# A change to a kernel

A Trainium2 kernel in raw Bass. Each change is traced through the code before it is run; then its result is given, and at the end why.

## The inputs

The reference program's inputs, by name, type and shape:

~~~text
x: float32 [64, 32, 512]
itok_B_3_7: int32 [64]
itok_B_2_6: int32 [64]
L0_cond_weight: float32 [8, 512, 512]
L0_ffn_gate: float32 [8, 16]
L0_ffn_kernel: float32 [512, 512]
L0_ffn_bias: float32 [512]
L0_ffn_lora_A: float32 [16, 32, 512]
L0_ffn_lora_B: float32 [16, 512, 32]
L0_ffn_lora_A_shared: float32 [32, 512]
L0_ffn_lora_B_shared: float32 [512, 32]
L1_cond_W_gate: float32 [1376, 512]
L1_cond_W_up: float32 [1376, 512]
L1_cond_W_down: float32 [512, 1376]
L1_cond_A_gate: float32 [1, 16, 16, 512]
L1_cond_B_gate: float32 [1, 16, 1376, 16]
L1_cond_A_up: float32 [1, 16, 16, 512]
L1_cond_B_up: float32 [1, 16, 1376, 16]
L1_cond_A_down: float32 [1, 16, 16, 1376]
L1_cond_B_down: float32 [1, 16, 512, 16]
L1_ffn_W: float32 [512, 512]
L1_ffn_b: float32 [512]
L1_ffn_A: float32 [64, 512]
L1_ffn_B: float32 [512, 64]
L1_ffn_gate_w: float32 [4, 512]
L1_ffn_gate_b: float32 [4]
~~~

## The kernel

This version passes the check below. Parts that the changes do not touch are left out, as marked.

~~~python
from contextlib import ExitStack
import numpy as np
import concourse.bass as bass
from concourse import mybir
F32 = mybir.dt.float32
F32R = mybir.dt.float32r
I32 = mybir.dt.int32
U32 = mybir.dt.uint32
ACT = mybir.ActivationFunctionType
ALU = mybir.AluOpType
AX = mybir.AxisListType
P = 128
ITEMS, ITEM_T, D = 64, 32, 512
TOKENS = ITEMS * ITEM_T
C = D // P
N_COND = 8
GROUPS, N_LORA, RANK0 = 8, 16, 32
BI = 4
BT = BI * ITEM_T
NBLK = (ITEMS + N_COND * (BI - 1)) // BI
SLOTS = NBLK * BI
F = 1376
NF = -(-F // P)
N_ADP, RANK1 = 16, 16
GI = P // RANK1
GT = GI * ITEM_T
RANKS = (8, 16, 32, 64)
RMAX = RANKS[-1]
NR = len(RANKS)
RS = RMAX + NR
LINKS = 9 + NR
TB = 512
NTB = TOKENS // TB
NGT = TB // GT
# ... lines 35 to 38 left out
W_EVERY = TOKENS // BT // N_COND
# ... lines 40 to 44 left out
HALF = P // 2
# ... lines 46 to 62 left out
def constants():
# ... lines 64 to 85 left out
    slot = p % HALF // RANK1
# ... lines 87 to 92 left out
    put("chunk_row", np.arange(NF)[None] * N_ADP * RANK1 + p % RANK1)
    put("fix_row", np.concatenate([3 * (p % RANK1) + p // HALF, 3 * (p % RANK1) + 2], 1))
    return c
def two_layers(nc, a, out):
    with ExitStack() as ctx:
        base = -(-nc.sbuf_base // LINE) * LINE
        top = {"at": base}
        def sb(name, shape, dt, at=None):
            size = 4 * int(np.prod(shape[1:]))
            if at is None:
                at = top["at"]
                top["at"] = at + -(-size // 32) * 32
            return nc.alloc_sbuf_tensor_at(name, list(shape), dt, offset=at)
# ... lines 106 to 117 left out
        k_hi, k_lo = pair("kern", [P, C, D])
        kfold = sb("kfold", [P, C, D], F32, at=k_at)
        kraw = sb("kraw", [P, C, D], F32, at=k_at + 4 * C * D)
# ... lines 121 to 138 left out
        tok1 = sb("tok1", [P, SUB, D], F32, at=h0_at)
        bd_hi, bd_lo = pair("bd", [P, NGT, D], at=h0_at)
        s1_at = top["at"]
        ra_raw = sb("ra_raw", [P, C, RS], F32)
        ra_lo = sb("ra_lo", [P, C, RS], F32R, at=s1_at)
# ... lines 144 to 150 stand in the diff
        cand = sb("cand", [P, NBIN, N_ADP], F32, at=s1_at + 8 * NBIN * N_ADP)
        at_b = {"at": s1_at}
        def small(name, shape, dt=F32):
            size = 4 * int(np.prod(shape[1:]))
            at = at_b["at"]
# ... lines 156 to 189 left out
        gate_v = sb("gate_v", [P, 4, GROUPS], F32)
# ... lines 191 to 195 left out
        idx_s = sb("idx_s", [P, NBLK], U32)
# ... lines 197 to 235 left out
        idx_x = sb("idx_x", [P, AHEAD], U32)
        sent = sb("sent", [P, AHEAD], U32)
# ... lines 238 to 276 left out
        fix_a = sb("fix_a", [P, NGT, D], F32)
        fix_b = sb("fix_b", [P, NGT, D], F32)
# ... lines 279 to 282 left out
        gu_hi, gu_lo = pair("gu", [P, 2, 2 * D])
        htb_hi, htb_lo = pair("htb", [P, C, TB], at=gu_at)
        at_hi, at_lo = pair("at", [P, NGT, D])
        assert top["at"] == w_at + 3 * slot_bytes
        gu_raw = sb("gu_raw", [P, 2 * D], F32)
# ... lines 288 to 293 stand in the diff
        tm = sb("tm", [P, 2, TB], F32)
        mexp = sb("mexp", [P, SUB, RMAX], F32, at=tm_at)
        td_at = top["at"]
        td_hi, td_lo = pair("td", [P, TB])
        r64_hi, r64_lo = pair("r64", [P, TB], at=td_at)
# ... lines 299 to 304 stand in the diff
        psG = psum("psG", [P, TB])
        psU = psum("psU", [P, TB])
        psX = psum("psX", [P, TB])
        H0_BANK = (psX, psT, psG, psU)
        A_BANK = (psG, psU)
        X_BANK = (psX, psG, psT)
        HT0 = ((ht0_hi, ht0_lo), (ht1_hi, ht1_lo))
        HT2 = ((hta_hi, hta_lo), (htb_hi, htb_lo))
        TOK = (tok0, tok1)
        def cst(name, rows=P):
            return const[0:rows, CONST_AT[name]:CONST_AT[name] + CONST_W[name]]
        def sixteen(rows=P):
# ... lines 317 to 322 stand in the diff
            ids1_f sel1_ps onehot1_s count1_ps perm1_s pos1_ps item1_ready mask1_ready idx_tab_ready x_all_in
            gsel_f sh_hi_s g_hi_s la_hi_s la_lo_s lb_hi_s lb_lo_s sh_lo_s g_lo_s
            kern_ps kfold_s kern_f kern_hi kern_lo aeff_ps beff_ps aeff_done beff_even beff_odd
            w_hi_s w_lo_s xs_hi xs_lo c_ps c_out0 c_out1 c_st0 c_st1 c_st2 c_st3
# ... lines 327 to 333 stand in the diff
        S = {n: sem(n) for n in names}
        block = ctx.enter_context(nc.Block())
        def value(eng, count):
            return count if isinstance(count, int) else eng.to_reg(count)
        def alone(eng):
            eng.wait_ge(S["const_in"], 16)
        def last(fc, before=0):
            return isinstance(fc, int) and fc == NF - 1 - before
        def chunks(eng, body, head, tail):
            rounds = (NF - head - tail) // UNROLL
            for fc in range(head):
                body(fc, fc // 2, fc % 2)
            with eng.Fori(0, rounds) as i:
                for k in range(head, head + UNROLL):
                    body(UNROLL * i + k, UNROLL // 2 * i + k // 2, k % 2)
            for fc in range(head + UNROLL * rounds, NF):
                body(fc, fc // 2, fc % 2)
        def item_cols(eng, b):
            _, at = nc.values_load_multi_w_load_instructions(item_at[0:1, b * BI:b * BI + BI], engines=[eng.engine],
                                                             min_val=0, max_val=TOKENS - ITEM_T)
            return at
        def block_cols(eng, t, part=range(TB // BT)):
            cols = []
            for q in part:
                b = TB // BT * t + q
                _, at = nc.values_load_multi_w_load_instructions(item1_at[0:1, b * BI:b * BI + BI], engines=[eng.engine],
# ... lines 360 to 368 stand in the diff
            eng.wait_ge(S["c_ps"], blocks)
        def scattered(eng):
            for ring in range(RING):
                eng.wait_ge(S[f"c_st{ring}"], 16 * len(range(ring, NBLK, RING)))
        def ae_of(t):
            return a_eff[:, :, t * R2:t * R2 + R2].unsqueeze(2).broadcast_to([P, C, 2, R2])
        def doubled(ae):
            return ae[:].rearrange("p c (k n) -> p c k n", k=2)
        def tokens_of(t):
            return slice(t * TB, t * TB + TB)
        @block.sync
        def _(sp):
# ... lines 381 to 388 left out
            def load_w(k):
                e = sp.value_load(w_order[0:1, k:k + 1], min_val=0, max_val=N_COND - 1)
                sp.dma_start(w_raw[:, k, :], a["cond_w"][bass.ds(e, 1), :, :].rearrange("e p n -> (e p) n")
                             ).then_inc(S[f"w_in{k}"], 16)
            sp.wait_ge(S["order_ready"], 1)
            load_w(0)
            sp.wait_ge(S["xg_sent"], 1)
            load_x(2)
# ... lines 397 to 411 stand in the diff
            sp.dma_start(const[ITEMS:P, wide], a["const"][ITEMS:P, wide]).then_inc(S["small_in"], 16)
            sp.wait_ge(S["kern_f"], 1)
            sp.dma_start(lora_a[:], a["lora_a"]).then_inc(S["lora_a_in"], 16)
            multiplied(sp, 16)
            sp.dma_start(lora_b[:], a["lora_b"]).then_inc(S["lora_b_in"], 16)
            multiplied(sp)
# ... lines 418 to 423 left out
            def load_gu(fc, n):
                sp.wait_ge(S["gu_hi_s"], n)
                sp.wait_ge(S["gu_lo_s"], n)
                sp.dma_start(gu_raw[:], a["gu"][bass.ds(fc, 1), :, :].rearrange("f p n -> (f p) n")
                             ).then_inc(S["gu_in"], 16)
            load_h0(0)
            load_h0(1)
            load_gu(0, 0)
            load_h0(2)
# ... lines 433 to 439 stand in the diff
                sp.dma_start(rb_raw[0:RMAX], a["rb"]).then_inc(S["late_in"], 16)
                sp.dma_start(rb_raw[RMAX:2 * RMAX], a["rb"]).then_inc(S["late_in"], 16)
            def body(t):
                def load(fc, j, par):
                    n = NF * t + fc
                    if not last(fc):
                        load_gu(fc + 1, n + 1)
                    sp.wait_ge(S["dn_hi_s"], n)
                    sp.wait_ge(S["dn_lo_s"], n)
                    sp.dma_start(dn_raw[:], a["dn"][bass.ds(fc, 1), :, :].rearrange("f p n -> (f p) n")
                                 ).then_inc(S["dn_in"], 16)
                chunks(sp, load, 2, 1)
                if t < NTB - 1:
                    load_gu(0, NF * t + NF)
# ... lines 454 to 463 left out
        def _(pool):
            def low(dst, x, hi, s):
                pool.tensor_tensor(dst, x, hi, ALU.subtract).then_inc(s, 1)
            def scatter(b):
                ring = b % RING
                pool.indirect_dma_start(h0_dram, bass.IndirectOffsetOnAxis(idx_s[:, b:b + 1], 0), h0[:, ring, :], None
                                        ).then_inc(S[f"c_st{ring}"], 16)
            pool.wait_ge(S["idx_x_ready"], 1)
            for b in range(AHEAD):
                pool.indirect_dma_start(h0[:, b, :], None, a["x"], bass.IndirectOffsetOnAxis(idx_x[:, b:b + 1], 0)
                                        ).then_inc(S[f"xg_in{b}"], 16)
                if b == 1:
                    pool.tensor_copy(sent[:], idx_x[:]).then_inc(S["xg_sent"], 1)
            pool.wait_ge(S["idx_ready"], 1)
            for b in range(NBLK):
# ... lines 479 to 485 stand in the diff
                pool.wait_ge(S["bd_lo_s"], t)
                for k, dst in enumerate((fix_a, fix_b)):
                    for g in range(NGT):
# ... lines 489 to 534 stand in the diff
                body(t)
        @block.scalar
        def _(act):
            def high(dst, x, s, n=1):
                act.activation(dst, x, ACT.Copy).then_inc(s, n)
# ... lines 540 to 544 left out
            high(sh_r[:], sh[:], S["sh_hi_s"])
# ... lines 546 to 548 left out
            def high_w(e):
                act.wait_ge(S[f"w_in{e}"], 16)
                high(w_hi[:, e, :], w_raw[:, e, :], S["w_hi_s"])
            def high_xg(b):
                act.wait_ge(S["xg_ps"], b + 1)
                high(xs_hi[:, b].rearrange("p c j n -> p (c j n)"), X_BANK[b][:], S["xs_hi"], BI)
            def high_xs(b):
                at = item_cols(act, b)
                act.wait_ge(S["c_ps"], b - AHEAD + 1)
                for j in range(BI):
                    high(xs_hi[:, b % AHEAD, :, j, :], x_all[:, :, bass.ds(at[j], ITEM_T)], S["xs_hi"])
# ... lines 560 to 564 left out
            def high_w0(c):
                high(w_hi[:, 0, c * D:c * D + D], w_raw[:, 0, c * D:c * D + D], S["w_hi_s"])
# ... lines 567 to 579 left out
            for b in range(NBLK):
# ... lines 581 to 584 left out
                if b in SPLIT_AT:
                    high_w(SPLIT_AT[b])
                if b == NBLK - AHEAD:
                    act.wait_ge(S["lora_a_in"], 16)
                    multiplied(act, 16)
                    high(la_hi[:], lora_a[:], S["la_hi_s"])
            act.wait_ge(S["gsel_f"], 1)
            high(g_hi[:], gsel[:], S["g_hi_s"])
            multiplied(act)
            act.wait_ge(S["lora_b_in"], 16)
            high(lb_hi[:], lora_b[:], S["lb_hi_s"])
# ... lines 596 to 608 left out
            def high_h0(t):
                for c in range(C):
                    act.wait_ge(S["h0t_ps"], C * t + c + 1)
                    high(HT0[t % 2][0][:, c, :], H0_BANK[c][:], S["h0t_hi"])
            def high_gu(par, n, free):
                act.wait_ge(S["gu_in"], 16 * (n + 1))
                act.wait_ge(S["up_ps"], free)
                high(gu_hi[:, par, :], gu_raw[:], S["gu_hi_s"])
            def high_bu(par, gathers):
                act.wait_ge(S[f"ab_in{par}"], 16 * NGT * gathers)
                high(bu[:, par], ab[:, par, :, P:STAB], S["bu_hi_s"])
            def high_at(t):
                for g in range(NGT):
                    act.wait_ge(S["at_ps"], NGT * t + g + 1)
                    high(at_hi[:, g, :], A_BANK[g][:], S["at_hi_s"])
            high_h0(0)
            for t in range(NTB):
                act.wait_ge(S["t0_m"], t + 1)
                high(r64_hi[:], r64_a[:], S["t0_hi"])
                if t == 3:
                    act.wait_ge(S["item1_ready"], 1)
                    taken = block_cols(act, 0)
                if t < NTB - 1:
                    act.wait_ge(S["t0_ps"], t + 1)
                    high(doubled(ae_hi), ae_of(t + 1), S["ae_s"])
# ... lines 634 to 637 left out
                    high(be[0:R2], b_eff[:, t + 1, :], S["be_s"])
            def high_x1(t, at):
                act.wait_ge(S["x1_f"], C * NTB)
                act.wait_ge(S["up_ps"], NF * t)
                for j, col in enumerate(at):
                    i = j * ITEM_T
                    high(x1_hi[:, :, i:i + ITEM_T], x_all[:, :, bass.ds(col, ITEM_T)], S["x1_hi_s"])
            def high_tg(t, k):
                act.wait_ge(S["tg_m"], 4 * t + 2 * k + 2)
                high(tg_hi[:, k, :], tm[:, k, :], S["tg_hi_s"])
            def put_h(t, at):
                act.wait_ge(S["h_ps"], C * t + 2)
                for j, col in enumerate(at):
                    i = j * ITEM_T
                    act.activation(h_all[:, 0:2, bass.ds(col, ITEM_T)], psD[:, 0:2, i:i + ITEM_T], ACT.Copy
# ... lines 653 to 656 left out
            high_x1(0, taken)
# ... lines 658 to 661 left out
            def body(t):
                taken, placed = [], []
                def step(fc, j, par):
                    n = NF * t + fc
                    first = isinstance(fc, int) and fc == 0
                    if not first and not last(fc):
                        high_gu(1 - par, n + 1, n)
# ... lines 669 to 685 stand in the diff
                    act.wait_ge(S["act_f_s"], n + 1)
                    high(act_hi[:, par, :], act_f[:], S["act_hi_s"])
                    if first:
# ... lines 689 to 699 stand in the diff
                act.wait_ge(S["td_m"], t + 1)
                high(td_hi[:], tm[:, 1, :], S["td_hi_s"])
                if t < NTB - 1:
                    high_gu(0, NF * t + NF, NF * t + NF)
                    high_bu(0, (NF // 2 + 1) * (t + 1) + 1)
                    high_tg(t + 1, 0)
                    high_tg(t + 1, 1)
                    high_gu(1, NF * t + NF + 1, NF * t + NF)
                    high_bu(1, NF // 2 * (t + 1) + 1)
                put_h(t, placed)
            for t in range(NTB):
                body(t)
            def high_h(t):
                act.wait_ge(S["lin_ps"], max(t - 1, 0))
                for c in range(C):
                    if t == 0:
                        act.wait_ge(S[f"h_out{c // 2}"], ITEMS)
                    high(HT2[t % 2][0][:, c, :], h_all[:, c, tokens_of(t)], S["h_hi_s"])
            high_h(0)
            high_h(1)
            for t in range(NTB):
                act.wait_ge(S["r_ps"], t + 1)
                act.activation(scores[RMAX:RS, :], psX[RMAX:RS, :], ACT.Identity,
                               bias=bias[RMAX:RS, 2 * C:2 * C + 1]).then_inc(S["r_sb"], 1)
                act.activation(scores[0:RMAX, :], psX[0:RMAX, :], ACT.Copy).then_inc(S["r_sb"], 1)
# ... lines 725 to 727 left out
                high(r64_hi[:], r64[:], S["xa_hi"])
# ... lines 729 to 731 left out
        def _(dve):
            def low(dst, x, hi, s):
                dve.tensor_tensor(dst, x, hi, ALU.subtract).then_inc(s, 1)
# ... lines 735 to 750 left out
            then(dve.tensor_tensor(over[:], psX[0:ITEMS, N_COND:2 * N_COND].unsqueeze(2)
                                   .broadcast_to([ITEMS, N_COND, ITEMS // BI]),
                                   cst("fours", ITEMS).unsqueeze(1).broadcast_to([ITEMS, N_COND, ITEMS // BI]),
                                   ALU.is_gt))
            then(dve.tensor_reduce(nblk[:], over[:], AX.X, ALU.add))
            then(dve.scalar_tensor_tensor(out=key[:], in0=nblk[:], scalar=-1.0, in1=cst("adapter_eighth", ITEMS),
                                          op0=ALU.mult, op1=ALU.add))
            then(dve.tensor_tensor(ahead[:], key[:].unsqueeze(1).broadcast_to(square),
                                   key[:].unsqueeze(2).broadcast_to(square), ALU.is_lt))
# ... lines 760 to 793 left out
            dve.tensor_scalar(item_at[:], psT[0:1, 0:SLOTS], float(ITEM_T), None, ALU.mult).then_inc(S["item_ready"], 1)
# ... lines 795 to 813 left out
            def fill_bins():
# ... lines 815 to 817 left out
                then(dve.scalar_tensor_tensor(out=cand[:], in0=far[:], scalar=FAR,
                                              in1=upto[:, 0].unsqueeze(1).broadcast_to(across),
                                              op0=ALU.mult, op1=ALU.add))
                both(dve.tensor_reduce(least[:], cand[:], AX.X, ALU.min),
                     dve.tensor_tensor(step_z[:], upto[:, 1], below[:, 0], ALU.subtract))
                both(dve.tensor_tensor(short[:], least[:], upto[:, 1], ALU.subtract),
                     dve.scalar_tensor_tensor(out=step_h[:], in0=miss[:, 1], scalar=0.0, in1=step_z[:],
                                              op0=ALU.is_gt, op1=ALU.mult))
                both(dve.scalar_tensor_tensor(out=short_h[:], in0=miss[:, 1], scalar=0.0, in1=short[:],
                                              op0=ALU.is_gt, op1=ALU.mult),
                     dve.tensor_tensor(from_z[:], below[:, 0], step_h[:], ALU.add))
                then(dve.tensor_tensor(room[:], miss[:, 0], short_h[:], ALU.add))
            def find_fillers():
                then(dve.tensor_tensor(far[:], upto[:, 1].unsqueeze(1).broadcast_to(across),
                                       from_z[:].unsqueeze(2).broadcast_to(across), ALU.is_le))
                both(dve.tensor_tensor(cand[:], far[:], upto[:, 1].unsqueeze(1).broadcast_to(across), ALU.mult),
# ... lines 834 to 838 left out
            def rank_items():
                then(dve.tensor_tensor(qm[:], rank1[:], room[0:ITEMS], ALU.add))
                then(dve.tensor_tensor(qo[:], qm[:], onehot1[:], ALU.mult))
# ... lines 842 to 844 left out
            def place_fillers():
                then(dve.scalar_tensor_tensor(out=past[:], in0=first4[0:ITEMS], scalar=rank_m[:], in1=fills[:],
                                              op0=ALU.is_le, op1=ALU.mult))
                both(dve.scalar_tensor_tensor(out=hit[:], in0=end4[0:ITEMS], scalar=rank_m[:], in1=past[:],
                                              op0=ALU.is_gt, op1=ALU.mult),
                     dve.tensor_tensor(moved[:], cst("bin_end", ITEMS), end4[0:ITEMS], ALU.subtract))
                both(dve.tensor_tensor(hit_at[:], hit[:], moved[:], ALU.mult),
                     dve.scalar_tensor_tensor(out=own_at[:], in0=room[0:ITEMS], scalar=float(BI),
                                              in1=cst("bin_end", ITEMS), op0=ALU.add, op1=ALU.subtract))
                then(dve.tensor_tensor(own_in[:], own_at[:], onehot1[:], ALU.mult))
            def place_items():
                then(dve.scalar_tensor_tensor(out=there[:], in0=own_in[:], scalar=is_own[:], in1=hit_at[:],
                                              op0=ALU.mult, op1=ALU.subtract))
                both(dve.tensor_reduce(less[:], there[:], AX.X, ALU.add),
                     dve.tensor_scalar(is_fill[:], is_own[:], -1.0, 1.0, ALU.mult, ALU.add))
# ... lines 860 to 862 left out
                dve.tensor_scalar(perm1_f[:], perm1[:], is_fill[:], None, ALU.mult).then_inc(S["perm1_s"], 1)
            def item_places():
                dve.wait_ge(S["pos1_ps"], 1)
                dve.tensor_scalar(item1_at[:], psX[0:1, 0:ITEMS], float(ITEM_T), None, ALU.mult
                                  ).then_inc(S["item1_ready"], 1)
                then(dve.tensor_tensor(slot1[:], psX[:, ITEMS:2 * ITEMS], cst("half_slot"), ALU.add))
                dve.tensor_scalar(mask1[:], slot1[:], cst("slot_of_row"), 0.5, ALU.is_equal, ALU.mult
                                  ).then_inc(S["mask1_ready"], 1)
            def gather_rows():
                then(dve.tensor_scalar(row_f[:], filler[:], float(N_ADP - 1), None, ALU.min))
                then(dve.tensor_tensor(row_b[:], row_f[:], cst("fill_row"), ALU.mult))
                then(dve.tensor_tensor(row_g[:], row_b[:], cst("own_row"), ALU.add))
                then(dve.tensor_reduce(idx_base[:], row_g[:].rearrange("p (g k) -> p g k", k=2), AX.X, ALU.add))
                dve.tensor_tensor(idx_tab[:], idx_base[:].unsqueeze(2).broadcast_to([P, GROUPS, NF]),
                                  cst("chunk_row").unsqueeze(1).broadcast_to([P, GROUPS, NF]), ALU.add
                                  ).then_inc(S["idx_tab_ready"], 1)
# ... lines 879 to 884 stand in the diff
                then(dve.tensor_tensor(dummy[:], empty[:], cst("dummy"), ALU.mult))
                then(dve.tensor_tensor(item_s[:], item_g[:], dummy[:], ALU.add))
                then(dve.tensor_tensor(sel_s[:], item_s[:].rearrange("p (b j) -> p b j", j=BI),
                                       cst("quadrant").unsqueeze(1).broadcast_to([P, NBLK, BI]), ALU.mult))
                then(dve.tensor_reduce(row_s[:], sel_s[:], AX.X, ALU.add))
                dve.tensor_scalar(idx_s[:], row_s[:], float(ITEM_T), cst("row_in_item"), ALU.mult, ALU.add
                                  ).then_inc(S["idx_ready"], 1)
            def low_w(e):
                dve.wait_ge(S["w_hi_s"], split_w(e))
                low(w_lo[:, e, :], w_raw[:, e, :], w_hi[:, e, :], S["w_lo_s"])
# ... lines 895 to 898 left out
            def low_xs(b):
                at = item_cols(dve, b)
                for j in range(BI):
                    dve.wait_ge(S["xs_hi"], BI * b + j + 1)
                    low(xs_lo[:, b % AHEAD, :, j, :], x_all[:, :, bass.ds(at[j], ITEM_T)],
# ... lines 904 to 909 left out
            def low_w0(c):
                dve.wait_ge(S["w_hi_s"], c + 1)
                low(w_lo[:, 0, c * D:c * D + D], w_raw[:, 0, c * D:c * D + D], w_hi[:, 0, c * D:c * D + D], S["w_lo_s"])
# ... lines 913 to 921 left out
            for b in range(NBLK):
# ... lines 923 to 926 left out
                if b in SPLIT_AT:
                    low_w(SPLIT_AT[b])
                if b == 12:
                    dve.wait_ge(S["kraw_in"], 16)
                    dve.wait_ge(S["kfold_s"], C)
                    dve.tensor_tensor(kraw[:], kfold[:], kraw[:], ALU.add).then_inc(S["kern_f"], 1)
                if b == NBLK - AHEAD:
                    dve.wait_ge(S["gate_in"], 16)
                    dve.tensor_tensor(gsel[:].rearrange("p k (g r) -> p (k g) r", r=RANK0),
                                      cst("delta").unsqueeze(1).broadcast_to([P, 4 * GROUPS, RANK0]),
                                      gate_v[:].rearrange("p k g -> p (k g)").unsqueeze(2)
                                      .broadcast_to([P, 4 * GROUPS, RANK0]), ALU.mult).then_inc(S["gsel_f"], 1)
                    dve.wait_ge(S["la_hi_s"], 1)
                    low(la_lo[:], lora_a[:], la_hi[:], S["la_lo_s"])
                if b == NBLK - AHEAD + 1:
                    dve.wait_ge(S["g_hi_s"], 1)
                    low(g_lo[:], gsel[:], g_hi[:], S["g_lo_s"])
# ... lines 944 to 959 left out
            def first_layer(t):
# ... lines 961 to 966 left out
                dve.tensor_tensor(r64_a[:], psX[:], cst("group_mask"), ALU.mult).then_inc(S["t0_m"], 1)
# ... lines 968 to 997 left out
                if t == 2:
                    taken.extend(block_cols(dve, 0, (0, 1)))
                add(3)
            def low_at(t):
                for g in range(NGT):
                    dve.wait_ge(S["at_hi_s"], NGT * t + g + 1)
                    low(at_lo[:, g, :], A_BANK[g][:], at_hi[:, g, :], S["at_lo_s"])
            def low_bu(par, n):
                dve.wait_ge(S["bu_hi_s"], n + 1)
                low(bu[HALF:P, par], ab[HALF:P, par, :, P:STAB], bu[HALF:P, par], S["bu_lo_s"])
            taken = []
            for t in range(NTB):
                first_layer(t)
            def low_x1(t, at):
                for j, col in enumerate(at):
                    i = j * ITEM_T
                    dve.wait_ge(S["x1_hi_s"], TB // ITEM_T * t + j + 1)
                    low(x1_lo[:, :, i:i + ITEM_T], x_all[:, :, bass.ds(col, ITEM_T)], x1_hi[:, :, i:i + ITEM_T],
                        S["x1_lo_s"])
            def masked(dst, ps, r, t, s):
                items = TB // ITEM_T
                dve.tensor_tensor(dst.rearrange("p (i n) -> p i n", n=ITEM_T), ps.rearrange("p (i n) -> p i n", n=ITEM_T),
                                  mask1[r, t * items:t * items + items].unsqueeze(2)
                                  .broadcast_to([r.stop - r.start, items, ITEM_T]), ALU.mult).then_inc(s, 1)
            upper, lower = slice(0, HALF), slice(HALF, P)
            def mask_tg(t, k):
                dve.wait_ge(S["tg_ps"], t + 1)
                src = (upper, lower)[k]
                for half in (upper, lower):
                    masked(tm[half, k, :], psX[src, :], src, t, S["tg_m"])
            def low_tg(t, k):
                dve.wait_ge(S["tg_hi_s"], 2 * t + k + 1)
                low(tg_lo[:, k, :], tm[:, k, :], tg_hi[:, k, :], S["tg_lo_s"])
# ... lines 1031 to 1035 left out
            def put_h(t, at):
                dve.wait_ge(S["h_ps"], C * t + C)
                for j, col in enumerate(at):
                    i = j * ITEM_T
                    dve.tensor_copy(h_all[:, 2:4, bass.ds(col, ITEM_T)], psD[:, 2:4, i:i + ITEM_T]
                                    ).then_inc(S["h_out1"], 1)
            dve.wait_ge(S["x1_f"], C * NTB)
            low_x1(0, taken)
            dve.wait_ge(S["mask1_ready"], 1)
            open_tg(0)
            def body(t):
                taken, placed = [], []
                def step(fc, j, par):
# ... lines 1049 to 1061 stand in the diff
                    dve.tensor_tensor(act_f[:], psU[:], silu[:], ALU.mult).then_inc(S["act_f_s"], 1)
                    dve.wait_ge(S["act_hi_s"], n + 1)
# ... lines 1064 to 1080 stand in the diff
                dve.wait_ge(S["tg_lo_s"], 2 * (t + 1))
                masked(tm[:, 1, :], psT[:], slice(0, P), t, S["td_m"])
                if t < NTB - 1:
                    low_at(t + 1)
                dve.wait_ge(S["td_hi_s"], t + 1)
                low(td_lo[:], tm[:, 1, :], td_hi[:], S["td_lo_s"])
                if t < NTB - 1:
                    dve.wait_ge(S["td_lo_s"], t + 1)
                    open_tg(t + 1)
                    low_bu(0, NF * t + NF)
                put_h(t, placed)
            for t in range(NTB):
                body(t)
            def low_h(t):
                hi, lo = HT2[t % 2]
                for c in range(C):
                    dve.wait_ge(S["h_hi_s"], C * t + c + 1)
                    low(lo[:, c, :], h_all[:, c, tokens_of(t)], hi[:, c, :], S["h_lo_s"])
# ... lines 1099 to 1101 left out
            def second_layer(t):
# ... lines 1103 to 1118 left out
                link(dve.tensor_tensor(prob, e, soft[:, 5, :, 1:2].broadcast_to([P, SUB, NR]), ALU.mult))
                link(dve.tensor_reduce(soft[:, 6, :, 0], prob, AX.X, ALU.max))
                link(dve.reciprocal(soft[:, 6, :, 1], soft[:, 6, :, 0]))
                dve.tensor_tensor(soft[:, 7, :, 0], soft[:, 6, :, 0], soft[:, 6, :, 1], ALU.mult)
                link(dve.tensor_tensor(soft[:, 8], prob, soft[:, 6, :, 0:1].broadcast_to([P, SUB, NR]), ALU.is_ge))
                link(dve.tensor_scalar(soft[:, 9], soft[:, 8], -1.0, 1.0, ALU.mult, ALU.add))
                link(dve.tensor_copy(soft[:, 10, :, 0], soft[:, 7, :, 0]))
                for k in range(1, NR):
                    link(dve.tensor_tensor(soft[:, 10, :, k], soft[:, 10, :, k - 1], soft[:, 9, :, k - 1], ALU.mult))
# ... lines 1128 to 1130 left out
                for k, hi in enumerate(RANKS):
# ... lines 1132 to 1152 left out
        def _(pe):
            ident = cst("ident")
# ... lines 1155 to 1189 left out
            def turn_x(b):
# ... lines 1191 to 1193 left out
                for c in range(C):
                    mm = pe.transpose(X_BANK[b][:, c * P:c * P + P], h0[:, b, c * P:c * P + P], ident)
                mm.then_inc(S["xg_ps"], 1)
            def adapter(b):
                return pe.value_load(blk_w[0:1, b * BI:b * BI + 1], min_val=0, max_val=N_COND - 1)
            def cond(b, e):
                if b == 0:
                    pass
                elif b < W_EVERY * N_COND:
                    count = value(pe, e + C)
                    alone(pe)
                    pe.wait_ge(S["w_lo_s"], count)
                else:
                    pe.wait_ge(S["w_lo_s"], split_w(N_COND - 1))
# ... lines 1208 to 1213 left out
                for c in range(C):
# ... lines 1215 to 1220 left out
                    mm = pe.matmul(ps, xh, w[1], start=False, stop=c == C - 1)
                    if b == 0 and c == 1:
                        turn_x(1)
                mm.then_inc(S["c_ps"], 1)
# ... lines 1225 to 1235 left out
            for c in range(C):
                ps = (psG, psU)[c // 2][:, (c % 2) * 256:(c % 2) * 256 + 256]
                for k in range(4):
                    mm = product(ps, both(la_hi, la_lo, al, k, slice(c * P, c * P + P)),
                                 both(g_hi, g_lo, al, k, al), k == 0, k == 3)
                if c % 2:
                    mm.then_inc(S["aeff_ps"], 1)
# ... lines 1243 to 1245 left out
            for j in range(NTB // 2):
                for k in range(4):
                    mm = product(psD[:, j, :], both(g_hi, g_lo, al, k, slice(j * P, j * P + P)),
                                 both(lb_hi, lb_lo, al, k, al), k == 0, k == 3)
                mm.then_inc(S["beff_ps"], 1)
            pe.wait_ge(S["aeff_done"], 2)
            def turn_h0(t):
# ... lines 1253 to 1257 left out
                for c in range(C):
                    for s in range(SUB):
                        mm = pe.transpose(H0_BANK[c][:, s * P:s * P + P], TOK[t % 2][:, s, c * P:c * P + P], ident)
                    mm.then_inc(S["h0t_ps"], 1)
            turn_h0(0)
            def first_layer(t):
                hi, lo = HT0[t % 2]
                def kern(o):
# ... lines 1266 to 1278 left out
                for c in range(C):
                    pe.wait_ge(S["h0t_lo"], C * t + c + 1)
                    mm = product(psX[:], both(ae_hi, ae_lo, al, c, al), both(hi, lo, al, c, al), c == 0, c == C - 1)
                mm.then_inc(S["t0_ps"], 1)
                kern(0)
                if t == 2:
                    pe.wait_ge(S["t0_m"], t + 1)
                    pe.wait_ge(S["perm1_s"], 1)
                    pe.matmul(psX[:, 0:ITEMS], cst("item_no", ITEMS), perm1[:], start=True, stop=True)
                    pe.matmul(psX[:, ITEMS:2 * ITEMS], cst("ones", ITEMS), perm1_f[:], start=True, stop=True
                              ).then_inc(S["pos1_ps"], 1)
                kern(1)
# ... lines 1291 to 1298 left out
                kern(2)
                lora(2)
                kern(3)
                lora(3)
            def turn_a(t):
                pe.wait_ge(S["fix_in"], 64 * (t + 1))
                pe.wait_ge(S["silu_s"], NF * t)
                pe.wait_ge(S["act_f_s"], NF * t)
                for g in range(NGT):
                    for c in range(C):
                        mm = pe.transpose(A_BANK[g][:, c * P:c * P + P], fix_a[:, g, c * P:c * P + P], ident)
                    mm.then_inc(S["at_ps"], 1)
            for t in range(NTB):
                first_layer(t)
            def ranks(t):
                pe.wait_ge(S["t0_m"], NTB)
                pe.wait_ge(S["ad_lo_s"], NF * t)
                pe.wait_ge(S["at_lo_s"], NGT * (t + 1))
                for g in range(NGT):
                    cols = slice(g * GT, g * GT + GT)
                    pe.wait_ge(S["x1_lo_s"], TB // ITEM_T * t + GI * (g + 1))
                    for c in range(C):
                        mm = product(psX[:, cols], both(at_hi, at_lo, al, g, slice(c * P, c * P + P)),
                                     both(x1_hi, x1_lo, al, c, cols), g == 0 and c == 0, c == C - 1)
                mm.then_inc(S["tg_ps"], 1)
            ranks(0)
            def body(t):
                def down(par, n, opens, closes):
# ... lines 1327 to 1329 left out
                    for g in range(NGT):
                        cols = slice(g * GT, g * GT + GT)
                        mm = stacked(psT[:, cols], ad[:, par, g * P:g * P + P], act_hi[:, par, cols],
                                     act_lo[:, par, cols], opens and g == 0, closes)
                    mm.then_inc(S["td_ps"], 1)
                    pe.wait_ge(S["dn_lo_s"], n)
                    for o in range(C):
                        mm = product(psD[:, o, :], both(dn_hi, dn_lo, al, par, slice(o * P, o * P + P)),
                                     both(act_hi, act_lo, al, par, al), opens, False)
                    mm.then_inc(S["dn_ps"], 1)
                def step(fc, j, par):
                    n = NF * t + fc
                    first = isinstance(fc, int) and fc == 0
                    def turn_down():
# ... lines 1344 to 1352 stand in the diff
                            product(ps[:], both(gu_hi, gu_lo, al, par, slice(at, at + P)),
                                    both(x1_hi, x1_lo, al, c, al), c == 0, False)
                    pe.wait_ge(S["bu_hi_s"], n + 1)
                    if not first:
                        turn_down()
                    pe.wait_ge(S["gu_lo_s"], n + 1)
                    pe.wait_ge(S["silu_s"], n)
                    gate_or_up(0, psG)
                    if first:
                        turn_down()
                    pe.wait_ge(S["act_f_s"], n)
                    gate_or_up(1, psU)
                    if first:
                        pe.wait_ge(S["tg_lo_s"], 2 * t + 2)
                    pe.wait_ge(S["bu_lo_s"], n + 1)
                    for k, (ps, s) in enumerate(((psG, "gate_ps"), (psU, "up_ps"))):
                        for g in range(NGT):
                            cols = slice(g * GT, g * GT + GT)
                            mm = stacked(ps[:, cols], bu[:, par, g, k * P:k * P + P], tg_hi[:, k, cols],
                                         tg_lo[:, k, cols], False, True)
                        mm.then_inc(S[s], 1)
                    if isinstance(fc, int) and fc == 1:
                        pe.wait_ge(S["td_m"], t)
                        pe.wait_ge(S["h_out0"], TB // ITEM_T * t)
                        pe.wait_ge(S["h_out1"], TB // ITEM_T * t)
                    if not first:
                        down(1 - par, n, isinstance(fc, int) and fc == 1, False)
                chunks(pe, step, 2, 1)
                if t < NTB - 1:
                    turn_a(t + 1)
                down((NF - 1) % 2, NF * (t + 1), False, True)
# ... lines 1384 to 1388 left out
                for o in range(C):
                    for g in range(NGT):
                        cols = slice(g * GT, g * GT + GT)
                        mm = product(psD[:, o, cols], both(bd_hi, bd_lo, al, g, slice(o * P, o * P + P)),
                                     both(td_hi, td_lo, al, cols), False, True)
                    mm.then_inc(S["h_ps"], 1)
            for t in range(NTB):
                body(t)
            def routed(t):
                hi, lo = HT2[t % 2]
                pe.wait_ge(S["r_sb"], 2 * t)
                for c in range(C):
                    pe.wait_ge(S["h_lo_s"], C * t + c + 1)
                    mm = product(psX[0:RS, :], both(ra_hi, ra_lo, al, c, al), both(hi, lo, al, c, al),
                                 c == 0, c == C - 1)
                mm.then_inc(S["r_ps"], 1)
            def second_layer(t):
                hi, lo = HT2[t % 2]
                def linear(o):
                    if t:
                        pe.wait_ge(S["out_v"], C * (t - 1) + o + 1)
                    for c in range(C):
                        mm = product(psD[:, o, :], both(wf_hi, wf_lo, al, c, slice(o * P, o * P + P)),
# ... lines 1412 to 1415 left out
                for s in range(SUB):
                    mm = pe.transpose(psG[:, s * NR:(s + 1) * NR], scores[RMAX:RS, s * P:(s + 1) * P],
                                      ident[RMAX:RS, RMAX:RS])
                mm.then_inc(S["sc_ps"], 1)
# ... lines 1420 to 1423 left out
                for s in range(SUB):
                    pe.transpose(psU[0:RMAX, s * P:(s + 1) * P], mexp[:, s, :], ident).then_inc(S["mask_ps"], 1)
# ... lines 1426 to 1437 left out
def kernel(**inputs):
# ... lines 1439 to 1453 left out
    gate = v["L0_ffn_gate"].reshape(GROUPS, 4, N_LORA // 4)
# ... lines 1455 to 1457 left out
    ab = np.stack([
# ... lines 1459 to 1492 left out
~~~

## The check

Each version is built for the chip and then run in the instruction-level simulator with its race detector on. The run must end, and the outputs must be finite and agree with the reference within bounds. A version can fail by a data race, a semaphore race, a deadlock, NaN or inf, wrong values, a read of memory that it has not written, or a refusal by the build. The simulator fills memory that was never written with NaN and refuses most reads of bytes that still belong to an earlier tile.

## Change 1, to the kernel above

~~~diff
--- before.py
+++ after.py
@@ -144,7 +144,6 @@
         rb_raw = sb("rb_raw", [P, D], F32)
         idx_tab = sb("idx_tab", [P, GROUPS, NF], U32)
         idx_fix = sb("idx_fix", [P, GROUPS, 2], U32)
-        idx_row = sb("idx_row", [P, 2, NGT], U32)
         tri = sb("tri", [P, NBIN, N_ADP], F32, at=s1_at)
         pre = sb("pre", [P, 2, NBIN, N_ADP], F32, at=s1_at + 4 * NBIN * N_ADP)
         far = sb("far", [P, NBIN, N_ADP], F32, at=s1_at + 4 * NBIN * N_ADP)
@@ -288,6 +287,7 @@
         dn_raw = sb("dn_raw", [P, D], F32)
         dn_hi, dn_lo = pair("dn", [P, 2, D])
         ab = sb("ab", [P, 2, NGT, STAB], F32)
+        ad_raw = sb("ad_raw", [P, 2, P], F32)
         bu = sb("bu", [P, 2, NGT, 2 * P], F32R)
         ad = sb("ad", [P, 2, NGT * P], F32R)
         tm_at = top["at"]
@@ -299,6 +299,7 @@
         ra_hi = sb("ra_hi", [P, C, RS], F32R)
         rb = sb("rb", [2 * RMAX, D], F32R)
         soft = sb("soft", [P, 12, SUB, NR], F32)
+        idx_down = sb("idx_down", [P, NTB, NF], U32)
         assert top["at"] <= w_end
         psD = psum("psD", [P, 4, TB])
         psT = psum("psT", [P, TB])
@@ -317,6 +318,7 @@
             return [rows, NBIN, N_ADP]
         h0_dram = nc.dram_tensor("h0_scratch", [TOKENS + SLOTS * ITEM_T, D], F32, kind="Internal").ap()
         fix_rows = a["fix"].rearrange("n (k d) -> (n k) d", k=3)
+        a_rows = a["ab"].rearrange("n (k d) -> (n k) d", k=3)
         names = """ids0_in const_in ends_in shared_in idx_x_ready xg_sent xg_in0 xg_in1 xg_in2 xg_ps gate_in small_in ids1_in lora_a_in lora_b_in kraw_in late_in
             w_in0 w_in1 w_in2 w_in3 w_in4 w_in5 w_in6 w_in7
             ids_f sort_v perm_s item_w_s sort_ps1 sort_ps2 sort_ps3 order_ready item_ready blk_ready idx_ready
@@ -327,7 +329,7 @@
             wf_hi_s wf_lo_s
             h0_in0 h0_in1 h0t_ps h0t_hi h0t_lo ae_s be_s ae_l be_l t0_ps t0_m t0_hi t0_lo x1_ps x1_f x1_hi_s x1_lo_s
             fix_in at_ps at_hi_s at_lo_s tg_ps tg_m tg_hi_s tg_lo_s bd_hi_s bd_lo_s
-            idx_r gu_in dn_in ab_in0 ab_in1 gu_hi_s gu_lo_s bu_hi_s bu_lo_s dn_hi_s dn_lo_s
+            gu_in dn_in ab_in0 ab_in1 ad_in0 ad_in1 gu_hi_s gu_lo_s bu_hi_s bu_lo_s dn_hi_s dn_lo_s
             ad_ps ad_hi_s ad_lo_s gate_ps up_ps silu_s act_f_s act_hi_s act_lo_s td_ps dn_ps
             td_m td_hi_s td_lo_s h_ps h_out0 h_out1 h_hi_s h_lo_s r_ps r_sb sc_ps sc_v exp_s soft_v mexp_s mask_ps
             xa_m xa_hi xa_lo lin_ps out_ps out_v out_st""".split()
@@ -360,9 +362,15 @@
                                                                  min_val=0, max_val=TOKENS - ITEM_T)
                 cols += at
             return cols
+        def columns(eng, fc, t, taken, placed):
+            for k, part in enumerate(((0, 1), (2, 3))):
+                if last(fc, 3 - k) and t < NTB - 1:
+                    taken.extend(block_cols(eng, t + 1, part))
+                if last(fc, 1 - k):
+                    placed.extend(block_cols(eng, t, part))
         def split_w(e):
             return C + e
-        SPLIT_AT = {max(W_EVERY * (k - 2), k - 1): k for k in range(1, N_COND)}
+        SPLIT_AT = {11 * (k - 1) // 4: k for k in range(1, N_COND)}
         def evacuated(eng, b):
             eng.wait_ge(S[f"c_out{b % 2}"], b // 2 + 1)
         def multiplied(eng, blocks=NBLK):
@@ -397,15 +405,17 @@
             load_x(3)
             load_w(1)
             load_w(2)
-            sp.dma_start(kraw[:], a["kern"]).then_inc(S["kraw_in"], 16)
-            sp.dma_start(gate_v[:], a["gate"]).then_inc(S["gate_in"], 16)
             sp.wait_ge(S["kern_ps"], C)
             sp.wait_ge(S["blk_ready"], 1)
             sp.wait_ge(S["idx_ready"], 1)
             sp.wait_ge(S["xg_ps"], AHEAD)
-            for k in range(3, N_COND):
-                sp.wait_ge(S["w_hi_s"], split_w(k - 3))
-                load_w(k)
+            for b, k in SPLIT_AT.items():
+                if k > 2:
+                    multiplied(sp, b - 4)
+                    load_w(k)
+                if k == 4:
+                    sp.dma_start(kraw[:], a["kern"]).then_inc(S["kraw_in"], 16)
+                    sp.dma_start(gate_v[:], a["gate"]).then_inc(S["gate_in"], 16)
             sp.dma_start(const[:, CONST_EARLY:], a["const"][:, CONST_EARLY:]).then_inc(S["small_in"], 16)
             sp.dma_start(bias[:], a["bias"]).then_inc(S["small_in"], 16)
             wide = slice(CONST_AT["adapter_no"], CONST_SORT)
@@ -433,7 +443,7 @@
             load_h0(3)
             def load_second():
                 sp.wait_ge(S["x1_f"], C * NTB)
-                sp.wait_ge(S["idx_tab_ready"], 2)
+                sp.wait_ge(S["idx_tab_ready"], 4)
                 sp.wait_ge(S["mask1_ready"], 1)
                 sp.dma_start(wf_raw[:], a["wf"]).then_inc(S["late_in"], 16)
                 sp.dma_start(ra_raw[:], a["ra"]).then_inc(S["late_in"], 16)
@@ -479,7 +489,7 @@
                 evacuated(pool, b)
                 scatter(b)
             multiplied(pool)
-            pool.wait_ge(S["idx_tab_ready"], 2)
+            pool.wait_ge(S["idx_tab_ready"], 4)
             def fixed(t):
                 pool.wait_ge(S["at_ps"], NGT * t)
                 pool.wait_ge(S["bd_hi_s"], t)
@@ -489,46 +499,42 @@
                         pool.indirect_dma_start(dst[:, g, :], None, fix_rows,
                                                 bass.IndirectOffsetOnAxis(idx_fix[:, NGT * t + g, k:k + 1], 0)
                                                 ).then_inc(S["fix_in"], 16)
-            def rows(t, fc, par, n):
-                pool.tensor_copy(idx_row[:, par, :].unsqueeze(2), idx_tab[:, NGT * t:NGT * t + NGT, bass.ds(fc, 1)]
-                                 ).then_inc(S["idx_r"], 1)
-                count = value(pool, n + 1)
-                alone(pool)
-                pool.wait_ge(S["idx_r"], count)
+            def rows(t, fc):
+                par = fc % 2
                 for g in range(NGT):
                     pool.indirect_dma_start(ab[:, par, g, :], None, a["ab"],
-                                            bass.IndirectOffsetOnAxis(idx_row[:, par, g:g + 1], 0)
+                                            bass.IndirectOffsetOnAxis(idx_tab[:, NGT * t + g, fc:fc + 1], 0)
                                             ).then_inc(S[f"ab_in{par}"], 16)
+                pool.indirect_dma_start(ad_raw[:, par, :], None, a_rows,
+                                        bass.IndirectOffsetOnAxis(idx_down[:, t, fc:fc + 1], 0)
+                                        ).then_inc(S[f"ad_in{par}"], 16)
             def low_gu(par, n):
                 pool.wait_ge(S["gu_hi_s"], n + 1)
                 low(gu_lo[:, par, :], gu_raw[:], gu_hi[:, par, :], S["gu_lo_s"])
-            def gathered(par, n):
+            def gathered(n):
                 pool.wait_ge(S["bu_hi_s"], n)
                 pool.wait_ge(S["bu_lo_s"], n)
                 pool.wait_ge(S["ad_ps"], n)
             def open_block(t):
-                gathered(0, NF * t)
-                rows(t, 0, 0, NF * t)
-                rows(t, 1, 1, NF * t + 1)
+                gathered(NF * t)
+                rows(t, 0)
+                rows(t, 1)
                 low_gu(0, NF * t)
             def body(t):
-                def step(fc, j, par):
-                    n = NF * t + fc
+                for fc in range(NF):
+                    n, par = NF * t + fc, fc % 2
                     if not last(fc):
                         low_gu(1 - par, n + 1)
                     pool.wait_ge(S["dn_hi_s"], n + 1)
                     low(dn_lo[:, par, :], dn_raw[:], dn_hi[:, par, :], S["dn_lo_s"])
                     if not last(fc) and not last(fc, 1):
-                        used = value(pool, n + 1)
-                        alone(pool)
-                        gathered(par, used)
-                        rows(t, fc + 2, par, n + 2)
-                    if isinstance(fc, int) and fc == 0:
+                        gathered(n + 1)
+                        rows(t, fc + 2)
+                    if fc == 0:
                         pool.wait_ge(S["bd_hi_s"], t + 1)
                         low(bd_lo[:], fix_b[:], bd_hi[:], S["bd_lo_s"])
                     if last(fc, 1) and t < NTB - 1:
                         fixed(t + 1)
-                chunks(pool, step, 1, 2)
             fixed(0)
             for t in range(NTB):
                 open_block(t)
@@ -669,17 +675,15 @@
                         high_bu(1 - par, (NF // 2 + par) * t + j + par + 1)
                     act.wait_ge(S["ad_ps"], n + 1)
                     act.wait_ge(S["dn_ps"], n if first else n - 1)
-                    high(ad[:, par, :], psX[:, 0:NGT * P], S["ad_hi_s"])
+                    high(ad[:, par, :].rearrange("p (g k n) -> p g k n", g=NGT, k=2)[:, :, 0, :],
+                         psX[:, 0:P].rearrange("p (g n) -> p g n", g=NGT), S["ad_hi_s"])
                     act.wait_ge(S["dn_in"], 16 * (n + 1))
                     high(dn_hi[:, par, :], dn_raw[:], S["dn_hi_s"])
-                    if last(fc, 1) and t == 2:
+                    if last(fc, 4) and t == 2:
                         high(ra_hi[:], ra_raw[:], S["wf_hi_s"])
-                    if last(fc, 1) and t == 3:
+                    if last(fc, 4) and t == 3:
                         high(rb[:], rb_raw[:], S["wf_hi_s"])
-                    if last(fc, 1) and t < NTB - 1:
-                        taken.extend(block_cols(act, t + 1))
-                    if last(fc):
-                        placed.extend(block_cols(act, t))
+                    columns(act, fc, t, taken, placed)
                     act.wait_ge(S["gate_ps"], n + 1)
                     act.wait_ge(S["act_f_s"], n)
                     act.activation(silu[:], psG[:], ACT.Silu).then_inc(S["silu_s"], 1)
@@ -689,11 +693,11 @@
                         act.wait_ge(S["fix_in"], 64 * (t + 1))
                         act.wait_ge(S["h_ps"], C * t)
                         high(bd_hi[:], fix_b[:], S["bd_hi_s"])
-                    if first and t > 1:
+                    if last(fc, 5) and t > 1:
                         act.wait_ge(S["late_in"], 64)
                         half = slice(2 * t - 4, 2 * t - 2)
                         high(wf_hi[:, half], wf_raw[:, half], S["wf_hi_s"])
-                chunks(act, step, 1, 1)
+                chunks(act, step, 1, 3)
                 if t < NTB - 1:
                     high_x1(t + 1, taken)
                     high_at(t + 1)
@@ -879,6 +883,11 @@
                 dve.scalar_tensor_tensor(out=idx_fix[:], in0=idx_base[:].unsqueeze(2).broadcast_to([P, GROUPS, 2]),
                                          scalar=3.0, in1=cst("fix_row").unsqueeze(1).broadcast_to([P, GROUPS, 2]),
                                          op0=ALU.mult, op1=ALU.add).then_inc(S["idx_tab_ready"], 1)
+                dve.wait_ge(S["idx_tab_ready"], 2)
+                by_pair = idx_tab[:].rearrange("p (t g) f -> p t g f", g=NGT)
+                for g, r in enumerate((slice(0, HALF), slice(HALF, P))):
+                    dve.tensor_scalar(idx_down[r], by_pair[r, :, g, :], 3.0, None, ALU.mult
+                                      ).then_inc(S["idx_tab_ready"], 1)
             def scatter_rows():
                 then(dve.tensor_copy(item_g[:], psT[:, 0:SLOTS]))
                 then(dve.tensor_scalar(empty[:], psT[:, SLOTS:2 * SLOTS], -1.0, 1.0, ALU.mult, ALU.add))
@@ -1049,13 +1058,10 @@
                     n = NF * t + fc
                     first = isinstance(fc, int) and fc == 0
                     dve.wait_ge(S["ad_hi_s"], n + 1)
-                    lower_ad = ad[:, par, :].rearrange("p (g k n) -> p g k n", g=NGT, k=2)[:, :, 1, :]
-                    low(lower_ad, psX[:, 0:NGT * P].rearrange("p (g k n) -> p g k n", g=NGT, k=2)[:, :, 1, :], lower_ad,
+                    parts = ad[:, par, :].rearrange("p (g k n) -> p g k n", g=NGT, k=2)
+                    low(parts[:, :, 1, :], psX[:, 0:P].rearrange("p (g n) -> p g n", g=NGT), parts[:, :, 0, :],
                         S["ad_lo_s"])
-                    if last(fc, 1) and t < NTB - 1:
-                        taken.extend(block_cols(dve, t + 1))
-                    if last(fc):
-                        placed.extend(block_cols(dve, t))
+                    columns(dve, fc, t, taken, placed)
                     dve.wait_ge(S["silu_s"], n + 1)
                     dve.wait_ge(S["up_ps"], n + 1)
                     dve.wait_ge(S["act_lo_s"], n)
@@ -1064,17 +1070,17 @@
                     low(act_lo[:, par, :], act_f[:], act_hi[:, par, :], S["act_lo_s"])
                     if not last(fc):
                         low_bu(1 - par, n + 1)
-                    if first and t > 1:
+                    if last(fc, 5) and t > 1:
                         dve.wait_ge(S["wf_hi_s"], 2 * t - 3)
                         half = slice(2 * t - 4, 2 * t - 2)
                         low(wf_lo[:, half], wf_raw[:, half], wf_hi[:, half], S["wf_lo_s"])
-                    if last(fc, 1) and t == 2:
+                    if last(fc, 4) and t == 2:
                         dve.wait_ge(S["wf_hi_s"], 2)
                         low(ra_lo[:], ra_raw[:], ra_hi[:], S["wf_lo_s"])
-                    if last(fc, 1) and t == 3:
+                    if last(fc, 4) and t == 3:
                         dve.wait_ge(S["wf_hi_s"], 4)
                         low(rb[RMAX:2 * RMAX], rb_raw[RMAX:2 * RMAX], rb[RMAX:2 * RMAX], S["wf_lo_s"])
-                chunks(dve, step, 1, 1)
+                chunks(dve, step, 1, 3)
                 if t < NTB - 1:
                     low_x1(t + 1, taken)
                 dve.wait_ge(S["td_ps"], NF * (t + 1))
@@ -1344,9 +1350,8 @@
                         if first:
                             pe.wait_ge(S["tg_m"], 4 * (t + 1))
                         pe.wait_ge(S["ad_lo_s"], n)
-                        for g in range(NGT):
-                            mm = pe.transpose(psX[:, g * P:g * P + P], ab[:, par, g, 0:P], ident)
-                        mm.then_inc(S["ad_ps"], 1)
+                        pe.wait_ge(S[f"ad_in{par}"], 16 * ((NF // 2 + 1 - par) * t + j + 1))
+                        pe.transpose(psX[:, 0:P], ad_raw[:, par, :], ident).then_inc(S["ad_ps"], 1)
                     def gate_or_up(k, ps):
                         for c in range(C):
                             at = k * D + c * P
~~~

### Trace

1. Hunks in order.
 - `idx_row` [P,2,NGT] goes.
 - `ad_raw` [P,2,P] F32 is added after `ab`, and `idx_down` [P,NTB,NF] U32 after `soft`.
 - `a_rows` views `a["ab"]` as rows of a third.
 - `idx_r` leaves the semaphores; `ad_in0/1` enter.
 - `columns` is a new helper; `SPLIT_AT` gets a new formula.
 - The sync queue paces `load_w(k)` by `c_ps` instead of `w_hi_s`, and moves the `kraw` and `gate_v` loads.
 - `idx_tab_ready` is awaited at 4.
 - The pool body becomes a static loop with one more gather per step.
 - The scalar queue writes the `ad` high half from `psX[:, 0:P]`; late splits move to `last(fc, 4)` and `last(fc, 5)`; the tail becomes 3.
 - The vector queue fills `idx_down`, changes the `ad` low half, and moves the same splits.
 - PE does one transpose, with an `ad_in` wait.

2. Numbers: P=128, HALF=64, NF=ceil(1376/128)=11, GT=8*32=256, NGT=2, NTB=4, NBLK=(64+24)//4=22, W_EVERY=2. AHEAD matches three `xg_in` semaphores, so 3.

3. Does `idx_down` hold the right rows? `by_pair[r, :, g, :]` has shape [64,4,11], equal to `idx_down[r]`. Partitions 0-63 take group 2t and 64-127 take group 2t+1. `ab` is [.., STAB] with `0:P` for down and `P:STAB` filling 2P columns of `bu`, so STAB=384 and a third is 128 wide. Row `3*idx` is exactly the `0:P` part. Values reach about 3*11*256=8448, exact in fp32.

4. Is replacing two transposes by one sound? Before, columns 0-63 of each group's transpose became the high half, and columns 64-127 minus their rounding became the low half. That works only if rows p and p+64 repeat; `slot = p % HALF // RANK1` and `chunk_row`'s `p % RANK1` agree, and `bu` puts its low half on `HALF:P` of the same gather. Thus group 1's rows on partitions 64-127 equal those on 0-63. After the single transpose, `"p (g n) -> p g n"` gives group g in columns 64g to 64g+63; `parts[:, :, 0, :]` gets high and `parts[:, :, 1, :]` gets `psX - high`. All operands are [128,2,64]. VectorE reads one PSUM tensor and one SBUF tensor, which is within the Trainium skill's PSUM page's limit of one PSUM input. Every column of `ad` is still written.

5. Counts for `idx_tab_ready`: table 1, fix 2, the vector queue waits for 2, then two `tensor_scalar` instructions give 4. The wait between write and read of `idx_tab` on one engine is present, as the Vector page's warning on same-engine reads demands. Pool and sync wait for 4, so both halves of `idx_down` are in place before the gathers.

6. `ad_in` counts. Even steps are 0,2,4,6,8,10: six per block; odd: five. PE waits for `16 * ((NF // 2 + 1 - par) * t + j + 1)`. At t=0, fc=0: 16. At t=1, fc=5: par 1, j=2, 16*(5+3)=128; five odd loads of t=0 plus fc 1,3,5 make eight. At t=3, fc=10: 16*(18+6)=384, which is 24 gathers. They agree.

7. May two gathers share one `ad_in` in flight, or overwrite `ad_raw` early? `rows(t, fc + 2)` follows `gathered(n + 1)`, whose `ad_ps >= n+1` means that transpose n has completed, itself after the previous gather's 16. `open_block(t)` waits for `ad_ps >= 11t`, so both parities are drained. One gather per semaphore is in flight, which meets the DMA page's rule. `ab` now has only the `bu` readers, and `bu_hi_s`/`bu_lo_s` cover them.

8. Removing `idx_row` also removes the pool's copy and `idx_r` waits. The offset operand is now `idx_tab[:, NGT*t+g, fc:fc+1]` with static fc, read-only after step 5. Nothing printed waits on `idx_r`. No pool register waits are left needing `alone`.

9. `ad` hazards: the scalar write waits for `dn_ps` as before. The vector write comes after `ad_hi_s >= n+1`, so it inherits that. PE's next transpose into `psX` waits for `ad_lo_s >= n`, so both readers of the bank have finished; the scalar read precedes `ad_hi_s`, which the vector queue awaited.

10. Does `last(fc, 5)` ever hold? It needs fc==5 to be a Python int. With head 1 and tail 3, `(11-4)//UNROLL` rounds: UNROLL 4 gives one round covering 1-4, and 5-10 are static. UNROLL 2 would leave fc 5 and 6 inside the loop and lose the splits. UNROLL's line is left out; nothing printed settles it, so this stays open. The `chunks(…, 2, 1)` callers divide 8 evenly for either value.

11. Order of late splits with fc 5 before 6: `wf_hi_s` goes 1 (wf, t=2), 2 (ra), 3 (wf, t=3), 4 (rb). The vector waits are 2t-3=1, 2, 3, 4. Unchanged. `late_in` 64 is awaited before the first of them.

12. `columns`: taken (0,1) at fc 7, (2,3) at 8; placed (0,1) at 9, (2,3) at 10. All four are static under tail 3, lists end in the old order with 16 entries each, and they are used only after `chunks`.

13. `SPLIT_AT`: old b for k=1..7 is 0,1,2,4,6,8,10; new is 0,2,5,8,11,13,16. Can PE starve? Slots are sorted by block count descending and there are at least 16 blocks, so slot k starts no earlier than block 2k, and every block from 16 on waits for `split_w(7)`=11. If a scalar iteration b serves `high_xs(b)`, it waits for `c_ps >= b-2`: slot 5 at 9 (needed at 10), slot 6 at 11 (12), slot 7 at 14 (14). All fit, the last exactly. If the iteration instead waited for block b itself, slot 7 would be split only after block 16, while block 16 needs it: a hang. The body lines (581 to 584 and 923 to 926) are left out. The printed `c_ps, b - AHEAD + 1` and the sync pacing at `b - 4`, two blocks before `b - 2`, match the first reading.

14. Sync pacing: k=3 waits for `c_ps` 1, k=4 for 4, k=5 for 7, k=6 for 9, k=7 for 12. Each is below the split's own point. `kraw` and `gate_v` go out after k=4, before the vector queue's b==12 needs `kraw_in`; that needs only `c_ps` 4. `w_raw[:, k, :]` is a distinct slot for each k, so dropping the `w_hi_s` wait exposes no overwrite in the printed lines.

15. Space: `ad_raw` 1024 bytes and `idx_down` 176 (192 padded) lie under `assert top["at"] <= w_end`; the total cannot be formed. That region shares bytes with the condition weights, so could the vector write of `idx_down` hit a live slot? `ad_raw` is safe: `multiplied(pool)` precedes its gathers. The call of `gather_rows` is left out. It is defined after `item_places`, which waits for `pos1_ps` from `first_layer(2)`, and that position fits a call after the weights are used, without proving it.

16. Weighing: data flow, counts and reuse of the new gather close. Among the open points are the tight split schedule (a hang if read otherwise), `UNROLL` and the time of the `idx_down` write. The riskiest new access is PE's read of `ad_raw`, closed by the `ad_in` wait and `gathered`'s `ad_ps`. The forecast is a pass, with a hang as the chief alternative.

Verdict before the run: it passes the check (chance of passing: 70 in 100).

### Result

The version deadlocked.

~~~text
DeadlockException: Deadlock detected!
simulate(): machine quiescent with 5 timeline(s) still parked — deadlock:
  Core 0: DVE waits for ACT, ACT waits for PE, PE waits for DVE.
  The program has branches, so an instruction said to be still to come may never run.
  Core 0: DVE is stuck at I-14724 (FusedRegOps, just before kernel.py:738): xs_hi (Sem167) is 76 and must be >= 77. ACT I-2712 (Activation, kernel.py:545) would add 1, but comes 12 instructions after I-2668, where ACT is stuck; 11 more instructions would add to it.
  Core 0: ACT is stuck at I-2668 (EventSemaphore, just before kernel.py:570): c_ps (Sem169) is 16 and must be >= 17. PE I-10912 (Matmult, kernel.py:1227) would add 1, but comes 20 instructions after I-10868, where PE is stuck; 5 more instructions would add to it.
  Core 0: PE is stuck at I-10868 (EventSemaphore, just before kernel.py:1225): w_lo_s (Sem166) is 10 and must be >= 11. DVE I-6729 (TensorTensor, kernel.py:738) would add 1, but comes 8 instructions after I-14724, where DVE is stuck.
  Core 0: PL is stuck at I-893 (RegisterMove, just before kernel.py:479): c_out0 (Sem170) is 8 and must be >= 9. ACT I-2669 (Activation, kernel.py:570) would add 1, but comes 1 instruction after I-2668, where ACT is stuck; 2 more instructions would add to it.
  Core 0: SP is stuck at I-363 (EventSemaphore, just before kernel.py:433): c_ps (Sem169) is 16 and must be >= 22. PE I-10912 (Matmult, kernel.py:1227) would add 1, but comes 20 instructions after I-10868, where PE is stuck; 5 more instructions would add to it.
~~~

## Trying a fix

Step 13's second reading is the fault: ACT holds `c_ps` at 16 before line 570, DVE waits for `xs_hi` 77, and PE needs `w_lo_s` 11, not 10. A repair can split slot k by iteration 2k-1; slots 4 to 6 also miss that bound, so the `SPLIT_AT` formula changes.

~~~diff
--- before.py
+++ after.py
@@ -371,5 +371,5 @@
         def split_w(e):
             return C + e
-        SPLIT_AT = {11 * (k - 1) // 4: k for k in range(1, N_COND)}
+        SPLIT_AT = {W_EVERY * (k - 1): k for k in range(1, N_COND)}
         def evacuated(eng, b):
             eng.wait_ge(S[f"c_out{b % 2}"], b // 2 + 1)
~~~

Slots 1 to 7 are now split in iterations 0, 2, 4, 6, 8, 10 and 12. Slot k is needed no earlier than block 2k, so one block of margin remains. The paced loads wait for `c_ps` 0, 2, 4, 6 and 8, all reachable. A left-out alias of `w_raw` could race, and an `UNROLL` of 2 or the write of `idx_down` could show a second fault once the first layer ends. A pass is likelier than not. Chance of passing: 77 in 100.

The patched version passed the check.

The run confirms that spacing the splits by `W_EVERY` cures the cycle; the patched version was not run on a chip. "ACT holds `c_ps` at 16" is false: ACT waits for it, and PE raises it. Slots 3 to 7 are split one to four iterations earlier than the change set them, and slot 3's load now waits for `c_ps` 0, so `c_ps` no longer paces it.

## Why change 1 failed

The lines of the two loops that decide this are left out, but the message fixes their order. PE, with `c_ps` at 16, stands before block 16 and needs the low half of slot 7. DVE makes that half only after a wait for `xs_hi` 77, which is 4 * 19 + 1, the first item of block 19. ACT raises `xs_hi` to that count only after its wait for `c_ps` 17, the end of block 16.

Iteration b thus awaits the end of block b before its split, so a split that block 2k may need has to come by iteration 2k-1. From `b >= W_EVERY * N_COND` on, no data can spare PE the wait. The old formula kept the bound, with slots 1 and 2 at 0 and 1, and slot k at 2k-4 from slot 3 on. A chip would be harmed too: the Trainium skill's page on debugging hangs lists unsatisfiable semaphore waits as a cause of hangs.

The trace in hindsight. Step 13 went wrong. It described this very hang ("slot 7 would be split only after block 16, while block 16 needs it"), then preferred the reading in which iteration b serves `high_xs(b)`, with `c_ps >= b-2`. Step 16 kept the hang only as the chief alternative.

The printed code leans the other way. `high_xg(b)` fills the first blocks from the three banks of `X_BANK`, and `high_xs(b)` waits for `c_ps` at `b - AHEAD + 1`, the moment block b - AHEAD is done. The loop also treats `b == NBLK - AHEAD` specially, which is where a lookahead of AHEAD runs out. These lines suggest that iteration b serves block b + AHEAD, and the message bears this out: in iteration 16 DVE waits for block 19. The sync pacing `b - 4` that the step used as support says nothing on this.

On that reading slots 4 to 7 may be needed from blocks 8, 10, 12 and 14, so the step's "All fit" was false for all four. Steps 10 and 15 left `UNROLL` and the `idx_down` write open; the patched version keeps both as they were, and its run ended with right values and no race.

To carry over. When a change moves where a software-pipelined loop prepares an operand, set the block whose completion that iteration already awaits against the first block that needs the operand, and include waits that no data can skip, such as the one at block 16 here.
